# A change to a kernel

A Trainium2 kernel in raw Bass. Each change is traced through the code before it is run; then its result is given, and at the end why.

## The inputs

From the reference program:

~~~python
kernel_name = 'mk_gnn_ffn_d1_gnn_r32_df2a62'
~~~

The reference program's inputs, by name, type and shape:

~~~text
x: float32 [3125, 256]
src: int32 [50000]
dst: int32 [50000]
edge_type_3: int32 [50000]
L0_gnn_Win: float32 [256, 256]
L0_gnn_b_in: float32 [256]
L0_gnn_Wq: float32 [3, 256, 256]
L0_gnn_bq: float32 [3, 256]
L0_gnn_Wk: float32 [3, 256, 256]
L0_gnn_bk: float32 [3, 256]
L0_gnn_Wv: float32 [3, 256, 256]
L0_gnn_bv: float32 [3, 256]
L0_gnn_Eemb: float32 [3, 3, 256]
L0_gnn_Wo: float32 [3, 256, 256]
L0_gnn_bo: float32 [3, 256]
L0_gnn_ln_g: float32 [3, 256]
L0_gnn_ln_b: float32 [3, 256]
L0_gnn_W1: float32 [256, 256]
L0_gnn_b1: float32 [256]
L0_gnn_W2: float32 [256, 256]
L0_gnn_b2: float32 [256]
L0_ffn_Wr: float32 [256, 8]
L0_ffn_br: float32 [8]
L0_ffn_ln_g: float32 [8, 256]
L0_ffn_ln_b: float32 [8, 256]
L0_ffn_W1: float32 [8, 256, 1024]
L0_ffn_b1: float32 [8, 1024]
L0_ffn_W2: float32 [8, 1024, 256]
L0_ffn_b2: float32 [8, 256]
~~~

## The kernel

This version passes the check below. Parts that the changes do not touch are left out, as marked.

~~~python
from collections import namedtuple
from contextlib import ExitStack
import numpy as np
import concourse.bass as bass
from concourse import mybir
ALU = mybir.AluOpType
ACT = mybir.ActivationFunctionType
AX = mybir.AxisListType
F32 = mybir.dt.float32
BF16 = mybir.dt.bfloat16
I32 = mybir.dt.int32
ds = bass.ds
P = 128
N, D, H, DH, E, L = 3125, 256, 4, 64, 50000, 3
NT = -(-N // P)
NP = NT * P
G = 5
NG = NT // G
W = 16
NW = NP // W
EC = -(-E // P)
EF = E // P
ER = E - EF * P
CH = 13
NCH = EF // CH
UB = 4
TURN = 4
# ... lines 28 to 33 stand in the diff
EPS = 1e-5
X = 8
HID = 1024
HC = HID // P
# ... lines 38 to 41 left out
assert NT % G == 0 and EF % (2 * CH) == 0 and ET >= (E + -(-N // W) * (P - 1)) // P
KN = 2 * G + 1
NOB = -(-(ET // TG) // 8)
# ... lines 45 to 48 left out
def build(nc, A, out):
    ctx = ExitStack()
    with ctx:
        def sb(name, shape, dt=F32):
            return ctx.enter_context(nc.sbuf_tensor(name, shape, dt))
# ... lines 54 to 58 left out
        kv_d = dram("kv_d", [NP, 2 * D])
        rec_d = dram("rec_d", [P * ET, 2], I32)
        wid_d = dram("wid_d", [P * 5], I32)
        ident = sb("ident", [P, P])
# ... lines 63 to 65 left out
        iotab = sb("iotab", [P, NW], BF16)
        tileid = sb("tileid", [P, 5])
        maskc = sb("maskc", [P, TG, D], BF16)
# ... lines 69 to 71 left out
        n_kv, n_qa, n_oh = TURN * UB * 2 * D, NW * W * H, ET * W // 2
        o_qa, o_oh = n_kv, n_kv + n_qa
        o_cnt = o_oh + 2 * n_oh
        arena = sb("arena", [P, o_cnt + NT * P])
# ... lines 76 to 91 stand in the diff
        early_b = early.bitcast(BF16)
        n_lo, n_code, n_win = 2 * CH * P, 2 * CH * NT * TYPES, 2 * CH * NW
        oh_lo = early_b[:, 0:n_lo].rearrange("p (b k n) -> p b k n", b=2, k=CH)
        oh_code = early_b[:, n_lo:n_lo + n_code].rearrange("p (b k n) -> p b k n", b=2, k=CH)
# ... lines 96 to 98 left out
        idx_in = early[:, at_f + 3 * EC:at_f + 6 * EC].bitcast(I32).rearrange("p (a c) -> p a c", a=3)
        sorting = arena[:, o_oh:o_oh + 4 * EC].bitcast(I32)
# ... lines 101 to 105 left out
        wt_i = sb("wt_i", [P, 2, NW], I32)
        wt_f = sb("wt_f", [P, NW])
        wt_end = sb("wt_end", [P, NW])
# ... lines 109 to 113 left out
        wid = sb("wid", [1, ET], I32)
# ... lines 115 to 121 left out
        rec = sb("rec", [P, ET, 2], I32)
        onehot = arena[:, o_oh:o_oh + n_oh].bitcast(BF16).rearrange("p (t s) -> p t s", s=W)
        ohT = arena[:, o_oh + n_oh:o_cnt].bitcast(BF16).rearrange("p (t n) -> p t n", n=P)
# ... lines 125 to 183 left out
        eid = sb("eid", [1, 64], I32)
        tokl = sb("tokl", [P, MT], I32)
        tok_s = sb("tok_s", [P, 2], I32)
        wcol = sb("wcol", [P, G, 2])
        yidx = sb("yidx", [P, G, 2], I32)
        x1_d = dram("x1_d", [NP, D])
        xn_d = dram("xn_d", [NP, D])
        tok_d = dram("tok_d", [P * MT, 1], I32)
        eid_d = dram("eid_d", [P], I32)
        y_d = dram("y_d", [P * MT, D])
        bank = [ctx.enter_context(nc.psum_tensor(f"bank{i}", [P, 512], F32)) for i in range(8)]
        bank_b = [b[:, :].bitcast(BF16) for b in bank]
        names = ("const_landed idx_landed start_ready spare fields_ready ohlo_ready ohcode_ready hist_used "
                 "hist_done hist_copied wincnt_done base_ready ohwin_ready rank_ready rank_read "
                 "slot_ready rec_blank rec_filled wid_ready wid_stored wid_landed rec_landed onehot_ready "
                 "ranks_all code_copied oht_done oht_copied cnt_done cnt_copied chain_s chain_r slot_copied "
                 " chain_in mean_ready std_ready x0_ready xT_done xT_ready proj_done hout_ready "
# ... lines 201 to 207 stand in the diff
                 "m_idx m_xT_done m_xe_ready m_h_done m_h_ready m_y_done m_y_ready "
                 "c_idx c_part c_out").split()
        S = namedtuple("Semaphores", names)(*[sem(n) for n in names])
        rows_landed = [sem(f"rows_landed{j}") for j in range(G)]
        rows_stored = [sem(f"rows_stored{j}") for j in range(G)]
        gathered = [sem(f"gathered{k}") for k in range(TURN * UB)]
# ... lines 214 to 218 left out
        consts = [(w_in[:, :, :], A.win), (b_in[:, :], A.b_in), (ident[:, :], A.c_ident), (identb[:, :], A.c_identb),
                  (below[:, :], A.c_below), (notbelow[:, :], A.c_notbelow), (selq, A.c_selq),
                  (iotab[:, :], A.c_iota), (tileid[:, :], A.c_tileid), (maskc[:, :, :], A.c_mask),
# ... lines 222 to 225 left out
        late = [(wf1, A.wf1), (wf2, A.wf2), (bf2, A.bf2), (scan0, A.c_scan0), (w2r, A.w2)]
        layer_weights = [(wq[:, :, :], A.wq), (bq[:, :], A.bq), (wkv[:, :, :], A.wkv), (bkv[:, :], A.bkv),
                         (wo[:, :, :], A.wo), (eeT[:, :, :], A.eeT), (bo4[:, :], A.bo4), (lng[:, :], A.lng), (lnb[:, :], A.lnb)]
        def hold(eng, s, value):
            eng.wait_ge(s, value)
            eng.sem_inc(S.spare, 1)
# ... lines 232 to 236 left out
        def _(sp):
# ... lines 238 to 241 left out
            sp.dma_start(rec_d.rearrange("(p t) x -> p t x", p=P), rec[:, :, :]).then_inc(S.rec_filled, 16)
# ... lines 243 to 257 left out
            sp.dma_start(wid[:, :], wid_d[0:ET].rearrange("(a t) -> a t", a=1)).then_inc(S.wid_landed, 16)
# ... lines 259 to 267 left out
            def q_stores(l, i):
                for j in range(G):
                    n = i * G + j
                    hold(sp, S.kvp_ready, l * NT + n + 3)
                    sp.dma_start(kv_d[rows(n), :], kvout[:, j, :]).then_inc(kvo_stored[j], 16)
            def q_phase(l):
                for j in range(G):
                    hold(sp, h_stored[j], (l + 1) * NG * 16 + 16)
                for dst, src in layer_weights:
                    sp.dma_start(dst, src[ds(l, 1)].squeeze(0) if not isinstance(l, int) else src[l]).then_inc(S.wl_landed, 16)
# ... lines 278 to 295 left out
            sp.dma_start(rec[:, :, :], rec_d.rearrange("(p t) x -> p t x", p=P)).then_inc(S.rec_landed, 16)
# ... lines 297 to 302 left out
            sp.wait_ge(S.sums_copied, (L + 1) * NT)
# ... lines 304 to 333 left out
            def w1_load(m, p, r):
                sp.dma_start(w1s[:, p, :], A.pack[ds(sp.snap(sreg[r]), 1)].squeeze(0)).then_inc(m_w1_landed[p], 16)
# ... lines 336 to 338 left out
            def m_turn(i, last):
                if not last:
                    sp.load(sreg, eid[0:1, ds(i * 2 + 2, 2)])
                for p in range(2):
# ... lines 343 to 346 left out
                    sp.dma_start(y_d[ds(m * P, P), :], hout[:, p, :]).then_inc(y_stored[p], 16)
# ... lines 348 to 361 left out
            with nc.sync.Fori(1, NG) as i:
# ... lines 363 to 365 left out
            for j in range(G):
                sp.wait_ge(rows_stored[j], NG * 48 + 32)
        @block.gpsimd
        def _(pool):
# ... lines 370 to 376 stand in the diff
            for j in range(G):
                pool.sem_inc(rows_stored[j], 32)
            for p in range(2):
                pool.sem_inc(y_stored[p], 16)
            for j in range(G):
                pool.sem_inc(h_stored[j], 16)
                pool.sem_inc(kvo_stored[j], 16)
            pool.sem_inc(S.start_ready, 1)
            pool.wait_ge(S.const_landed, 16 * nconst)
            pool.wait_ge(S.fields_ready, 1)
            def one_hot_code(c, b, k0, n):
                hold(pool, S.hist_used, c + 1)
                pool.tensor_copy(code_s[:, b, 0:n], code_f[:, ds(k0, n)]).then_inc(S.code_copied, 1)
# ... lines 390 to 399 left out
            def scatter(c, b, k0, n, r):
                hold(pool, S.slot_ready, c + 1)
                pool.tensor_copy(slot_s[:, b, 0:n], slot_all[:, ds(k0, n)]).then_inc(S.slot_copied, 1)
                pool.tensor_copy(pay_s[:, b, 0:n, :], pay[:, ds(k0, n), :]).then_inc(S.slot_copied, 1)
                hold(pool, S.slot_copied, 2 * c + 2)
                for k in range(n):
                    pool.indirect_dma_start(
                        rec_d, bass.IndirectOffsetOnAxis(slot_s[0:r, b, k:k + 1], 0), pay_s[0:r, b, k, :], None,
# ... lines 408 to 410 left out
            with nc.gpsimd.Fori(1, NCH // 2) as i:
# ... lines 412 to 416 left out
            pool.wait_ge(S.rec_landed, 16)
            def e_phase(l):
                hold(pool, S.sums_copied, (l + 1) * NT)
                pool.memset(acc, 0.0).then_inc(S.sums_zeroed, 1)
# ... lines 421 to 436 stand in the diff
                    for j in range(G):
                        n = i * G + j
                        hold(pool, S.upd_done, l * NT + n + 1)
                        pool.tensor_copy(cnt_s[:, j, :], cntT[:, ds(n, 1), :].squeeze(1)).then_inc(S.cnts_ready, 1)
            with nc.gpsimd.Fori(0, L - 1) as l:
# ... lines 442 to 448 left out
            for t in range(NT):
                r = min(P, N - t * P)
                for k in range(2):
                    pool.indirect_dma_start(
                        tok_d, bass.IndirectOffsetOnAxis(tok_at[0:r, 2, k, t:t + 1], 0), tokid[0:r, t:t + 1], None,
                    ).then_inc(S.tok_scattered, 16)
            pool.wait_ge(S.tokl_landed, 16)
            def m_gather(m, p):
                pool.tensor_copy(tok_s[:, p:p + 1], tokl[:, ds(m, 1)]).then_inc(S.m_idx, 1)
                hold(pool, S.m_idx, m + 1)
                pool.indirect_dma_start(xin[:, p, :], None, xn_d, bass.IndirectOffsetOnAxis(tok_s[:, p:p + 1], 0),
                                        ).then_inc(gathered[G + p], 16)
# ... lines 461 to 468 left out
            with nc.gpsimd.Fori(0, NG) as i:
                hold(pool, S.c_out, i * G + G)
                pool.tensor_copy(yidx[:, :, :], slot2[:, :, ds(i * G, G)].rearrange("p k t -> p t k")).then_inc(S.c_idx, 1)
                pool.tensor_copy(wcol[:, :, :], cols[:, 6:8, ds(i * G, G)].rearrange("p k t -> p t k")).then_inc(S.c_idx, 1)
                hold(pool, S.c_idx, 2 * i + 2)
                for j in range(G):
                    for k in range(2):
                        pool.indirect_dma_start(
                            (zb if k == 0 else xnb)[:, j, :], None, y_d, bass.IndirectOffsetOnAxis(yidx[:, j, k:k + 1], 0),
                        ).then_inc(gathered[j], 16)
        @block.vector
# ... lines 480 to 486 stand in the diff
                ins.then_inc(S.chain_s, 1)
                dve.wait_ge(S.chain_s, cs[0])
            dve.wait_ge(S.idx_landed, 16)
            src, dst, typ = idx_in[:, 0, :], idx_in[:, 1, :], idx_in[:, 2, :]
            link(dve.tensor_scalar(tmp_i, src, 7, None, ALU.arith_shift_right))
            link(dve.scalar_tensor_tensor(out=code_f, in0=tmp_i, scalar=float(TYPES), in1=typ,
                                          op0=ALU.mult, op1=ALU.add))
# ... lines 494 to 497 left out
            link(dve.tensor_scalar(tmp_i, src, W - 1, None, ALU.bitwise_and))
# ... lines 499 to 519 left out
            dve.sem_inc(S.hist_copied, 1)
# ... lines 521 to 527 left out
            dve.tensor_tensor(wt_base[:, 1, :], wt_base[:, 0, :], bank[3][:, 0:NW], ALU.add).then_inc(S.base_ready, 1)
# ... lines 529 to 531 left out
            dve.tensor_scalar(wid_i[:, :], wid_f[:, :], -1.0, None, ALU.add).then_inc(S.wid_ready, 1)
            def slots(c, b, k0, n):
# ... lines 534 to 551 left out
                dve.scalar_tensor_tensor(out=slot_all[:, ds(k0, n)], in0=rank_i[:, 1, 0:n], scalar=float(ET),
                                         in1=rank_i[:, 2, 0:n], op0=ALU.mult, op1=ALU.add).then_inc(S.slot_ready, 1)
# ... lines 554 to 558 left out
            def normalise(src, landed, chain, m, std_ready, dst, done):
# ... lines 560 to 566 left out
                dve.reciprocal(rs[:, :], sd[:, :]).then_inc(chain, 1)
                hold(dve, chain, m * KN + KN)
                for j in range(G):
                    dve.tensor_scalar(dst[:, j, :], src[:, j, :], mv[:, j, 0:1], rs[:, j:j + 1],
                                      ALU.subtract, ALU.mult).then_inc(done, 1)
            with nc.vector.Fori(0, NG) as i:
                normalise(xin, lambda j: hold(dve, rows_landed[j], (i + 1) * 16), S.chain_in, i, S.std_ready, x0, S.x0_ready)
                for j in range(G):
# ... lines 575 to 577 left out
                    dve.tensor_tensor(hout[:, j, :], bank[j][:, 0:D], b_in[:, :], ALU.add).then_inc(S.hout_ready, 1)
            def q_phase(l):
                hold(dve, S.wl_landed, (l + 1) * 16 * NWL)
                dve.tensor_scalar(bq8[:, :], bq[:, :], 1.0 / 8.0, None, ALU.mult).then_inc(S.bias_ready, 1)
                with nc.vector.Fori(0, NG) as i:
                    for j in range(G):
                        n = l * NT + i * G + j
                        hold(dve, S.kvp_done, n + 1)
# ... lines 586 to 638 stand in the diff
                dve.tensor_tensor(eewo[:, :], bank[7][0:TYPES, 0:D], bo4[:, :], ALU.add).then_inc(S.ee_ready, 1)
                with nc.vector.Fori(0, NG) as i:
                    for j in range(G):
                        n = l * NT + i * G + j
                        hold(dve, rows_landed[j], (NG * (2 + 2 * l) + i + 1) * 16)
                        hold(dve, S.upd_done, n + 1 + G)
                        dve.tensor_tensor(x0[:, j, :], bank[j][:, 0:D], xin[:, j, :], ALU.add).then_inc(S.h_u, 1)
                    hold(dve, S.h_u, (l * NG + i + 1) * G + G)
                    normalise(x0, lambda j: None, S.chain_u, l * NG + i, S.std_u, x0, S.x0_u)
                    for j in range(G):
                        n = l * NT + i * G + j
                        dve.wait_ge(S.x0_u, n + 1)
                        dve.tensor_tensor(x0[:, j, :], x0[:, j, :], lng[:, :], ALU.mult).then_inc(S.mean_u, 1)
                    for j in range(G):
                        n = l * NT + i * G + j
                        dve.wait_ge(S.mean_u, n + 1)
                        dve.tensor_tensor(x0[:, j, :], x0[:, j, :], lnb[:, :], ALU.add).then_inc(S.mean_ready, 1)
# ... lines 656 to 661 left out
            dve.wait_ge(S.rec_landed, 16)
            for c in range(4):
                n = ET // 4
                t = rec[:, c * n:(c + 1) * n, 1]
# ... lines 666 to 672 stand in the diff
                e_phase(l)
                u_phase(l)
                q_phase(l + 1)
            e_phase(L - 1)
            u_phase(L - 1)
            dve.wait_ge(S.w2_landed, 16 * len(late))
            with nc.vector.Fori(0, NG) as i:
                normalise(xo, lambda j: hold(dve, rows_landed[j], ROWS_F + (i + 1) * 32), S.chain_f, 3 * i, S.f_std, x0, S.f_x0)
                hold(dve, S.f_x0, (i + 1) * G)
                dve.tensor_tensor(x0, x0, xo, ALU.add).then_inc(S.f_xs, 1)
                hold(dve, S.f_xs, i + 2)
                dve.tensor_tensor(x0, x0, bf2[:, :].unsqueeze(1).to_broadcast([P, G, D]), ALU.add).then_inc(S.chain_y, 1)
                hold(dve, S.chain_y, i + 1)
                for j in range(G):
                    hold(dve, S.f_adj_done, i * G + j + 1)
                    hold(dve, rows_stored[j], (i + 1) * 32)
                    dve.tensor_tensor(hout[:, j, :], bank[j][:, 0:D], x0[:, j, :], ALU.add).then_inc(S.f_x1, 1)
# ... lines 690 to 692 left out
                dve.tensor_tensor(lg[:, ds(i * G, G), :], bank[5][:, 0:G * X].rearrange("p (j e) -> p j e", e=X),
                                  brw[:, :].unsqueeze(1).to_broadcast([P, G, X]), ALU.add).then_inc(S.f_lg_ready, 1)
# ... lines 695 to 707 left out
            dve.tensor_tensor(t1, lg[:, :, :], wide(tot), ALU.subtract).then_inc(S.r_exp, 1)
# ... lines 709 to 736 left out
            dve.sem_inc(S.r_occ, 1)
# ... lines 738 to 756 left out
            dve.scalar_tensor_tensor(out=tok_at[:, 2], in0=tok_at[:, 0], scalar=float(MT), in1=tok_at[:, 1],
                                     op0=ALU.mult, op1=ALU.add).then_inc(S.r_slots, 1)
            with nc.vector.Fori(0, MT // 2) as i:
                for p in range(2):
# ... lines 761 to 763 left out
                    dve.tensor_tensor(hout[:, p, :], bank[5 + p][:, 0:D], w1s[:, p, PACK - D:PACK], ALU.add).then_inc(S.m_y_ready, 1)
            dve.sem_inc(S.c_out, G)
            with nc.vector.Fori(0, NG) as i:
                for j in range(G):
# ... lines 768 to 770 left out
                    dve.scalar_tensor_tensor(out=x0[:, j, :], in0=zb[:, j, :], scalar=wcol[:, j, 0:1], in1=xo[:, j, :],
                                             op0=ALU.mult, op1=ALU.add).then_inc(S.c_part, 1)
                for j in range(G):
# ... lines 774 to 776 left out
                    dve.scalar_tensor_tensor(out=xin[:, j, :], in0=xnb[:, j, :], scalar=wcol[:, j, 1:2], in1=x0[:, j, :],
                                             op0=ALU.mult, op1=ALU.add).then_inc(S.c_out, 1)
        @block.scalar
        def _(act):
            for c in range(7):
                n = min(4, NT - 4 * c)
                act.wait_ge(S.cnt_done, c + 1)
                act.activation(cntT[:, 4 * c:4 * c + n, :], bank[6 + c % 2][0:TYPES, 0:n * P].rearrange("p (t n) -> p t n", n=P),
                               ACT.Copy).then_inc(S.cnt_copied, 1)
            with nc.scalar.Fori(0, NG) as i:
                hold(act, S.chain_in, i * KN + 2 * G)
                act.activation(sd[:, :], mv[:, :, 1], ACT.Sqrt, bias=epsc[:, :]).then_inc(S.std_ready, 1)
                for j in range(G):
                    n = i * G + j
                    hold(act, S.xT_done, n + 1)
                    act.activation(xT[:, j, :, :], bank[j][:, D:2 * D].rearrange("p (c n) -> p c n", n=P),
                                   ACT.Copy).then_inc(S.xT_ready, 1)
            def q_phase(l):
                hold(act, S.bias_ready, l + 1)
                with nc.scalar.Fori(0, NG) as i:
                    for j in range(G):
                        n = l * NT + i * G + j
                        hold(act, S.hT_done, n + 1 + G)
                        act.activation(xT[:, j, :, :], bank[j][:, 0:D].rearrange("p (c n) -> p c n", n=P),
                                       ACT.Copy).then_inc(S.hT_ready, 1)
                    for j in range(G):
                        n = l * NT + i * G + j
                        hold(act, S.q_done, n + 1)
                        for h in range(H):
                            r = (h % 2) * DH
                            ins = act.activation(
                                qt[:, ds((i * G + j) * (P // W), P // W), :].rearrange("p w (s h) -> p w s h", h=H)[:, :, :, h],
                                bank[j][r:r + DH, D + (h // 2) * P:D + (h // 2 + 1) * P].rearrange("p (w s) -> p w s", s=W),
# ... lines 810 to 839 stand in the diff
                    for j in range(G):
                        for r in range(2):
                            ins = act.activation(
                                aggT[r * DH:(r + 1) * DH, j, :, :].rearrange("p c (w s) -> p c w s", s=W),
                                acc[:, ds((i * G + j) * (P // W), P // W), :].rearrange("p w (s c r) -> p c w s r", c=KC, r=2)[:, :, :, :, r],
                                ACT.Copy)
                        ins.then_inc(S.sums_copied, 1)
                    hold(act, S.chain_u, (l * NG + i) * KN + 2 * G)
                    act.activation(sd[:, :], mv[:, :, 1], ACT.Sqrt, bias=epsc[:, :]).then_inc(S.std_u, 1)
            q_phase(0)
            for c in range(NOB):
                act.wait_ge(S.oht_done, c + 1)
# ... lines 852 to 858 stand in the diff
                e_phase(l)
                u_phase(l)
                q_phase(l + 1)
            e_phase(L - 1)
            u_phase(L - 1)
            with nc.scalar.Fori(0, NG) as i:
                def turned(done, off, to, ready):
                    for j in range(G):
                        hold(act, done, i * G + j + 1 + off)
                        act.activation(to[:, j, :, :], bank[j][:, 0:D].rearrange("p (c n) -> p c n", n=P), ACT.Copy).then_inc(ready, 1)
# ... lines 869 to 879 left out
                for j in range(G):
                    hold(act, S.f_zT_done, i * G + j + 1)
                    act.activation(xT[:, j, :, :], bank[j][:, D:2 * D].rearrange("p (c n) -> p c n", n=P), ACT.Copy).then_inc(S.f_zT_ready, 1)
                std(2)
            act.wait_ge(S.r_exp, 1)
            act.activation(small(0), small(1), ACT.Exp).then_inc(S.r_exped, 1)
# ... lines 886 to 911 left out
        def _(pe):
            pe.wait_ge(S.const_landed, 16 * nconst)
            pe.wait_ge(S.start_ready, 1)
            mm = pe.matmul
# ... lines 916 to 946 left out
            def ranks(c, b, n):
                pe.wait_ge(S.ohwin_ready, c + 1)
                def after(k):
# ... lines 950 to 952 left out
                for k in range(n):
                    mm(bank[4 + k % 2][:, 0:NW], below[:, :], oh_win[:, b, k, :],
                       start=False, stop=False, skip_group_check=True).then_inc(S.rank_ready, 1)
# ... lines 956 to 975 left out
            def q_phase(l):
                hold(pe, S.wl_landed, (l + 1) * 16 * NWL)
                with nc.tensor.Fori(0, NG) as i:
                    for j in range(G):
# ... lines 980 to 982 left out
                        for c in range(KC):
                            ins = pe.transpose(bank[j][:, c * P:(c + 1) * P], xin[:, j, c * P:(c + 1) * P], ident[:, :])
                        ins.then_inc(S.hT_done, 1)
                    for j in range(G):
                        n = l * NT + i * G + j
                        pe.wait_ge(S.hT_ready, n + 1)
                        for a in range(KC):
                            for c in range(KC):
                                ins = mm(bank[j][:, D + a * P:D + (a + 1) * P], wq[:, c, a * P:(a + 1) * P], xT[:, j, c, :],
                                         start=(c == 0), stop=(c == KC - 1), skip_group_check=True)
                        ins.then_inc(S.q_done, 1)
                        pe.wait_ge(S.kvp_ready, n + 1)
                        for c in range(KC):
                            ins = mm(bank[5 + j % 3][:, :], xT[:, j, c, :], wkv[:, c, :], start=(c == 0), stop=(c == KC - 1))
# ... lines 997 to 1040 stand in the diff
                    ins = mm(bank[7][0:TYPES, 0:D], eeT[:, c, :], wo[:, c, :], start=(c == 0), stop=(c == KC - 1))
                ins.then_inc(S.ee_done, 1)
                hold(pe, S.ee_ready, l + 1)
                with nc.tensor.Fori(0, NG) as i:
                    for j in range(G):
                        n = l * NT + i * G + j
                        pe.wait_ge(S.sums_copied, n + 1 + NT)
                        pe.wait_ge(S.cnts_ready, n + 1)
                        pe.wait_ge(S.h_u, n + 1)
                        for c in range(KC):
                            mm(bank[j][:, 0:D], aggT[:, j, c, :], wo[:, c, :], start=(c == 0), stop=False)
                        mm(bank[j][:, 0:D], cnt_s[:, j, :], eewo[:, :], start=False, stop=True).then_inc(S.upd_done, 1)
# ... lines 1053 to 1069 left out
            pe.wait_ge(S.w2_landed, 16 * len(late))
            with nc.tensor.Fori(0, NG) as i:
# ... lines 1072 to 1093 left out
                for j in range(G):
                    pe.wait_ge(S.f_zT_ready, i * G + j + 1)
                    for c in range(KC):
                        ins = mm(bank[5][:, j * X:(j + 1) * X], xT[:, j, c, :], wr[:, c, :], start=(c == 0), stop=(c == KC - 1),
                                 skip_group_check=True)
# ... lines 1099 to 1104 left out
            mm(bank[6][:, 256:256 + X], onesb[:, :], oex[:, 1, :, NT - 1], start=False, stop=True,
               skip_group_check=True).then_inc(S.r_rank, 1)
            def hidden(i, p):
                m = 2 * i + p
                pe.wait_ge(gathered[G + p], (L * NTURN + i + 1) * 16)
# ... lines 1110 to 1138 left out
def constants():
    bf = mybir.dt.np(BF16)
    r = np.arange(P)
    before = (r[:, None] < r[None, :])
# ... lines 1143 to 1208 left out
~~~

## The check

Each version is built for the chip and then run in the instruction-level simulator with its race detector on. The run must end, and the outputs must be finite and agree with the reference within bounds. A version can fail by a data race, a semaphore race, a deadlock, NaN or inf, wrong values, a read of memory that it has not written, or a refusal by the build. The simulator fills memory that was never written with NaN and refuses most reads of bytes that still belong to an earlier tile.

## Change 1, to the kernel above

~~~diff
--- before.py
+++ after.py
@@ -28,6 +28,9 @@
 ET = -(-(E // P + -(-N // W)) // (UB * TURN)) * UB * TURN
 NB = ET // UB
 NTURN = NB // TURN
+TILES = TURN * UB
+PAIRS = TILES // 2
+LAG = 4
 TG = 8
 KC = D // P
 BIG = float(2.0 ** 100)
@@ -76,16 +79,16 @@
         qa = arena[:, o_qa:o_oh].rearrange("p (w x) -> p w x", w=NW)
         qt, acc = qa[0:DH], qa[DH:P]
         kv = arena[:, 0:n_kv].rearrange("p (b u n) -> p b u n", b=TURN, u=UB)
-        gidx = sb("gidx", [P, TURN, UB], I32)
-        kt_s = sb("kt_s", [P, 2, KC, P])
-        qbd = sb("qbd", [P, 2, P])
+        gidx = sb("gidx", [P, 2, TILES // 2], I32)
+        kt_s = sb("kt_s", [P, 2, 2, KC, P])
+        qbd = sb("qbd", [P, 4, 2, P])
         sc = sb("sc", [P, 2, UB, H, H])
         mx = sb("mx", [P, 2, UB, H])
         sx = sb("sx", [P, 2, UB, H, H])
         ex = sb("ex", [P, 2, UB, H, H])
         sm = sb("sm", [P, 2, UB, H])
         rc = sb("rc", [P, 2, UB, H])
-        at = sb("at", [P, 2, UB, H, H])
+        at_s = sb("at_s", [P, 2, UB, H, H])
         att = sb("att", [P, 2, UB, W, H, H])
         selq = arena[:, o_cnt:o_cnt + P // W * P].rearrange("p (q n) -> p q n", q=P // W)
         early = arena[:, 0:n_kv]
@@ -201,7 +204,7 @@
                  "wl_landed bias_ready  hT_done hT_ready q_done q_ready kvp_done kvp_ready "
                  "ee_done ee_ready sums_zeroed sums_copied  "
                  "idx_ready kT_done kT_ready score_done score_read exp_in exp_out att_ready chain_e chain_a "
-                 "agg_done edges_all  cnts_ready upd_done chain_u mean_u std_u x0_u h_u  "
+                 "agg_done sums_read edges_all  cnts_ready upd_done chain_u mean_u std_u x0_u h_u  "
                  "f_hT_done f_xT_ready f_u_done f_r_ready f_adj_done chain_f f_std f_x0 f_xs chain_y f_x1 f_z f_xn f_zT_done "
                  "f_zT_ready f_lg_done f_lg_ready r_exp r_exped chain_x r_occ r_rank r_slots w2_landed tok_blank "
                  "tok_filled tok_scattered eid_stored eid_landed tokl_landed "
@@ -370,7 +373,8 @@
             pool.memset(rec[:, :, 0:1], 0).then_inc(S.rec_blank, 1)
             pool.memset(rec[:, :, 1:2], W).then_inc(S.rec_blank, 1)
             for s, k in ((S.hist_used, 2), (S.x0_ready, G), (S.hT_done, G), (S.q_ready, G), (S.kvp_ready, 2),
-                         (S.sums_copied, NT), (S.agg_done, TURN), (S.upd_done, G), (S.h_u, G), (S.score_read, 4)):
+                         (S.sums_copied, NT), (S.agg_done, PAIRS), (S.upd_done, G), (S.h_u, G), (S.score_read, 4),
+                         (S.att_ready, LAG), (S.sums_read, 2 * LAG)):
                 pool.sem_inc(s, k)
             for s, k in ((S.f_hT_done, G), (S.f_xs, 1), (S.c_part, G), (S.m_y_done, 2)):
                 pool.sem_inc(s, k)
@@ -421,16 +425,37 @@
                 hold(pool, S.sums_zeroed, l + 1)
                 for j in range(G):
                     hold(pool, kvo_stored[j], (l + 1) * NG * 16 + 16)
-                with nc.gpsimd.Fori(0, NTURN) as i:
-                    for b in range(TURN):
-                        n = l * NB + i * TURN + b
-                        hold(pool, S.agg_done, n + 1)
-                        pool.tensor_copy(gidx[:, b, :], rec[:, ds((i * TURN + b) * UB, UB), 0]).then_inc(S.idx_ready, 1)
-                        hold(pool, S.idx_ready, n + 1)
-                        for u in range(UB):
+                HT, HP = TILES // 2, PAIRS // 2
+                def indices(i, h):
+                    pool.tensor_copy(gidx[:, h, :], rec[:, ds(i * TILES + h * HT, HT), 0]).then_inc(S.idx_ready, 1)
+                def half(n, h, after):
+                    pool.wait_ge(S.idx_ready, pool.snap(n * 2 + h + 1))
+                    for p in range(h * HP, (h + 1) * HP):
+                        pool.wait_ge(S.agg_done, after[p])
+                        for t in (2 * p, 2 * p + 1):
                             pool.indirect_dma_start(
-                                kv[:, b, u, :], None, kv_d, bass.IndirectOffsetOnAxis(gidx[:, b, u:u + 1], 0),
-                            ).then_inc(gathered[b * UB + u], 16)
+                                kv[:, t // UB, t % UB, :], None, kv_d, bass.IndirectOffsetOnAxis(gidx[:, h, t - h * HT:t - h * HT + 1], 0),
+                            ).then_inc(gathered[t], 16)
+                def landed(h, value):
+                    for t in range(h * HT, (h + 1) * HT):
+                        pool.wait_ge(gathered[t], value)
+                indices(0, 0)
+                with nc.gpsimd.Fori(0, NTURN - 1) as i:
+                    n = l * NTURN + i
+                    after = [pool.snap(n * PAIRS + p + 1) for p in range(PAIRS)]
+                    before = pool.snap(n * 16)
+                    landed(1, before)
+                    indices(i, 1)
+                    half(n, 0, after)
+                    landed(0, pool.snap(n * 16 + 16))
+                    indices(i + 1, 0)
+                    half(n, 1, after)
+                n = l * NTURN + NTURN - 1
+                after = [pool.snap(n * PAIRS + p + 1) for p in range(PAIRS)]
+                landed(1, pool.snap(n * 16))
+                indices(NTURN - 1, 1)
+                half(n, 0, after)
+                half(n, 1, after)
             def u_phase(l):
                 hold(pool, S.edges_all, l + 1)
                 with nc.gpsimd.Fori(0, NG) as i:
@@ -480,7 +505,7 @@
         def _(dve):
             dve.memset(epsc[:, :], EPS).then_inc(S.chain_s, 1)
             dve.memset(wt_one[:, :], 1.0).then_inc(S.chain_s, 1)
-            dve.memset(qbd[:, :, :], 0.0).then_inc(S.chain_s, 1)
+            dve.memset(qbd[:, :, :, :], 0.0).then_inc(S.chain_s, 1)
             cs = [3]
             def link(ins):
                 cs[0] += 1
@@ -586,53 +611,74 @@
                         hold(dve, kvo_stored[j], (l * NG + i + 1) * 16)
                         dve.tensor_tensor(kvout[:, j, :], bank[5 + j % 3][:, :], bkv[:, :], ALU.add).then_inc(S.kvp_ready, 1)
             KE = 4
-            def softmax(l, i, b, first):
-                n = l * NB + i * TURN + b
-                p, q = b % 2, (b % 2) * 2
-                c = n * KE
-                dve.wait_ge(S.score_done, n + 1)
-                for h2 in range(2):
-                    dve.tensor_reduce(
-                        sc[:, p, 2 * h2:2 * h2 + 2], bank[q + h2][:, :].rearrange("p (t g s h) -> p t h g s", t=2, g=H, s=W),
-                        AX.X, ALU.max).then_inc(S.score_read, 1)
-                dve.wait_ge(S.score_read, 2 * n + 6)
-                dve.tensor_reduce(mx[:, p], sc[:, p], AX.X, ALU.max).then_inc(S.chain_e, 1)
-                dve.wait_ge(S.chain_e, c + 1)
-                dve.tensor_tensor(sx[:, p], sc[:, p], mx[:, p].unsqueeze(3).to_broadcast([P, UB, H, H]),
-                                  ALU.subtract).then_inc(S.exp_in, 1)
-                if not first:
-                    sums(l, i * TURN + b - 2, p)
-                dve.wait_ge(S.exp_out, n + 1)
-                dve.reduce_sum(sm[:, p], ex[:, p], AX.X).then_inc(S.chain_e, 1)
-                dve.wait_ge(S.chain_e, c + 2)
-                dve.reciprocal(rc[:, p], sm[:, p]).then_inc(S.chain_e, 1)
-                dve.wait_ge(S.chain_e, c + 3)
-                dve.tensor_tensor(at[:, p], ex[:, p], rc[:, p].unsqueeze(3).to_broadcast([P, UB, H, H]),
-                                  ALU.mult).then_inc(S.chain_e, 1)
-                dve.wait_ge(S.chain_e, c + 4)
-                dve.tensor_tensor(
-                    att[:, p].rearrange("p t s h g -> p t s (h g)"),
-                    at[:, p].rearrange("p t h g -> p t (h g)").unsqueeze(2).to_broadcast([P, UB, W, H * H]),
-                    onehot[:, ds((i * TURN + b) * UB, UB), :].unsqueeze(3).to_broadcast([P, UB, W, H * H]),
-                    ALU.mult).then_inc(S.att_ready, 1)
-            def sums(l, m, p):
-                n = l * NB + m
-                dve.load(wreg, wid[0:1, ds(m * UB, UB)])
-                dve.wait_ge(S.agg_done, n + 1 + TURN)
-                for u in range(UB):
-                    w = dve.snap(wreg[u])
-                    a = acc[:, ds(w, 1), :].squeeze(1)
-                    dve.tensor_tensor(a, bank[6 + p][0:DH, u * 64:(u + 1) * 64], a, ALU.add).then_inc(S.chain_a, 1)
-                    hold(dve, S.chain_a, n * UB + u + 1)
             def e_phase(l):
                 hold(dve, S.sums_zeroed, l + 1)
-                for b in range(TURN):
-                    softmax(l, 0, b, b < 2)
+                def best(p, at):
+                    dve.wait_ge(S.score_done, at[p])
+                    dve.tensor_reduce(
+                        sc[:, p // 2 % 2, 2 * (p % 2):2 * (p % 2) + 2], bank[p % 4][:, :].rearrange("p (t g s h) -> p t h g s", t=2, g=H, s=W),
+                        AX.X, ALU.max).then_inc(S.score_read, 1)
+                def exponents(j, n, at):
+                    q = j % 2
+                    dve.wait_ge(S.score_read, at[2 * j + 1 + 4])
+                    dve.tensor_reduce(mx[:, q], sc[:, q], AX.X, ALU.max).then_inc(S.chain_e, 1)
+                    dve.wait_ge(S.chain_e, dve.snap((n * TURN + j) * KE + 1))
+                    dve.tensor_tensor(sx[:, q], sc[:, q], mx[:, q].unsqueeze(3).to_broadcast([P, UB, H, H]),
+                                      ALU.subtract).then_inc(S.exp_in, 1)
+                def weights(i, j, n):
+                    q, c = j % 2, (n * TURN + j) * KE
+                    dve.wait_ge(S.exp_out, dve.snap(n * TURN + j + 1))
+                    dve.reduce_sum(sm[:, q], ex[:, q], AX.X).then_inc(S.chain_e, 1)
+                    dve.wait_ge(S.chain_e, dve.snap(c + 2))
+                    dve.reciprocal(rc[:, q], sm[:, q]).then_inc(S.chain_e, 1)
+                    dve.wait_ge(S.chain_e, dve.snap(c + 3))
+                    dve.tensor_tensor(at_s[:, q], ex[:, q], rc[:, q].unsqueeze(3).to_broadcast([P, UB, H, H]),
+                                      ALU.mult).then_inc(S.chain_e, 1)
+                    dve.wait_ge(S.chain_e, dve.snap(c + 4))
+                    dve.tensor_tensor(
+                        att[:, q].rearrange("p t s h g -> p t s (h g)"),
+                        at_s[:, q].rearrange("p t h g -> p t (h g)").unsqueeze(2).to_broadcast([P, UB, W, H * H]),
+                        onehot[:, ds((i * TURN + j) * UB, UB), :].unsqueeze(3).to_broadcast([P, UB, W, H * H]),
+                        ALU.mult).then_inc(S.att_ready, 2)
+                def windows(i):
+                    dve.load(wreg, wid[0:1, ds(i * TILES, TILES)])
+                def sums(n, p, done):
+                    dve.wait_ge(S.agg_done, done)
+                    for u in range(2):
+                        w = dve.snap(wreg[2 * p + u], min_val=0, max_val=NW - 1)
+                        a = acc[:, ds(w, 1), :].squeeze(1)
+                        for r in range(2):
+                            k = (n * PAIRS + p) * 4 + 2 * u + r
+                            c = ((p % 2) * 2 + u) * P + r * DH
+                            if u or r:
+                                dve.wait_ge(S.chain_a, dve.snap(k))
+                            ins = dve.tensor_tensor(a, bank[6 + p // 2 % 2][r * DH:(r + 1) * DH, c:c + DH], a, ALU.add)
+                            ins.then_inc(S.chain_a, 1)
+                    dve.wait_ge(S.chain_a, dve.snap((n * PAIRS + p) * 4 + 4))
+                    dve.sem_inc(S.sums_read, 1)
+                def turn(i, first):
+                    n = l * NTURN + i
+                    at = [dve.snap(n * PAIRS + p + 1) for p in range(PAIRS + LAG)]
+                    def late(p):
+                        if p >= LAG:
+                            if p == LAG:
+                                windows(i)
+                            sums(n, p - LAG, at[p + PAIRS - LAG])
+                        elif not first:
+                            sums(n - 1, p + PAIRS - LAG, at[p + PAIRS - LAG])
+                    for j in range(TURN):
+                        best(2 * j, at)
+                        late(2 * j)
+                        best(2 * j + 1, at)
+                        exponents(j, n, at)
+                        late(2 * j + 1)
+                        weights(i, j, n)
+                turn(0, True)
                 with nc.vector.Fori(1, NTURN) as i:
-                    for b in range(TURN):
-                        softmax(l, i, b, False)
-                sums(l, NB - 2, 0)
-                sums(l, NB - 1, 1)
+                    turn(i, False)
+                n = l * NTURN + NTURN - 1
+                for p in range(PAIRS - LAG, PAIRS):
+                    sums(n, p, dve.snap(n * PAIRS + p + 1 + PAIRS))
                 dve.sem_inc(S.edges_all, 1)
             def u_phase(l):
                 hold(dve, S.ee_done, l + 1)
@@ -666,7 +712,7 @@
                 dve.tensor_tensor(onehot[:, c * n:(c + 1) * n, :],
                                   iotab[:, 0:W].unsqueeze(1).to_broadcast([P, n, W]),
                                   t.unsqueeze(2).to_broadcast([P, n, W]), ALU.is_equal).then_inc(S.onehot_ready, 1)
-            wreg = [dve.alloc_register(f"wv{u}") for u in range(UB)]
+            wreg = [dve.alloc_register(f"wv{u}") for u in range(TILES)]
             dve.wait_ge(S.wid_landed, 16)
             dve.wait_ge(S.onehot_ready, 4)
             with nc.vector.Fori(0, L - 1) as l:
@@ -810,30 +856,38 @@
                                 ACT.Identity, bias=bq8[r:r + DH, h // 2:h // 2 + 1], scale=0.125)
                         ins.then_inc(S.q_ready, 1)
             def e_phase(l):
-                def tiles(i, b, us):
-                    for u in us:
-                        t = l * ET + (i * TURN + b) * UB + u
-                        hold(act, S.kT_done, t + 1)
-                        act.activation(kt_s[:, u % 2, :, :], bank[4 + u % 2][:, 0:D].rearrange("p (c n) -> p c n", n=P), ACT.Copy)
-                        w = act.snap(areg[u])
+                def queries(p):
+                    for u in range(2):
+                        w = act.snap(areg[2 * p + u], min_val=0, max_val=NW - 1)
                         q = qt[:, ds(w, 1), :].squeeze(1)
-                        act.activation(qbd[0:DH, u % 2, 0:64], q, ACT.Copy)
-                        act.activation(qbd[DH:P, u % 2, 64:128], q, ACT.Copy).then_inc(S.kT_ready, 1)
-                def exps(n, p):
-                    hold(act, S.exp_in, n + 1)
-                    act.activation(ex[:, p], sx[:, p], ACT.Exp).then_inc(S.exp_out, 1)
-                def batch(i, b, first):
-                    act.load(areg, wid[0:1, ds((i * TURN + b) * UB, UB)])
-                    tiles(i, b, (0, 1))
-                    if not first:
-                        exps(l * NB + i * TURN + b - 1, (b + 1) % 2)
-                    tiles(i, b, (2, 3))
-                for b in range(TURN):
-                    batch(0, b, b == 0)
-                with nc.scalar.Fori(1, NTURN) as i:
-                    for b in range(TURN):
-                        batch(i, b, False)
-                exps(l * NB + NB - 1, 1)
+                        act.activation(qbd[0:DH, p % 4, u, 0:64], q, ACT.Copy)
+                        act.activation(qbd[DH:P, p % 4, u, 64:128], q, ACT.Copy)
+                def keys(p, at):
+                    act.wait_ge(S.kT_done, at[p])
+                    act.activation(kt_s[:, p % 2], bank[4 + p % 2][:, :].rearrange("p (u c n) -> p u c n", u=2, n=P),
+                                   ACT.Copy).then_inc(S.kT_ready, 1)
+                def exps(n, j):
+                    act.wait_ge(S.exp_in, act.snap(n * TURN + j + 1))
+                    act.activation(ex[:, j % 2], sx[:, j % 2], ACT.Exp).then_inc(S.exp_out, 1)
+                def turn(i, first, last):
+                    n = l * NTURN + i
+                    at = [act.snap(n * PAIRS + p + 1) for p in range(PAIRS)]
+                    for p in range(PAIRS):
+                        keys(p, at)
+                        if p + 1 < PAIRS:
+                            queries(p + 1)
+                        elif not last:
+                            act.load(areg, wid[0:1, ds((i + 1) * TILES, TILES)])
+                            queries(0)
+                        if p % 2 == 0 and (p or not first):
+                            exps(n if p else n - 1, (p // 2 - 1) % TURN)
+                act.load(areg, wid[0:1, 0:TILES])
+                queries(0)
+                turn(0, True, False)
+                with nc.scalar.Fori(1, NTURN - 1) as i:
+                    turn(i, False, False)
+                turn(NTURN - 1, False, True)
+                exps(l * NTURN + NTURN - 1, TURN - 1)
             def u_phase(l):
                 hold(act, S.edges_all, l + 1)
                 with nc.scalar.Fori(0, NG) as i:
@@ -852,7 +906,7 @@
                 n = min(8, ET // TG - 8 * c)
                 act.activation(ohT[:, 8 * c:8 * c + n, :], bank_b[c % 2][:, 0:n * P].rearrange("p (t n) -> p t n", n=P),
                                ACT.Copy).then_inc(S.oht_copied, 1)
-            areg = [act.alloc_register(f"wa{u}") for u in range(UB)]
+            areg = [act.alloc_register(f"wa{u}") for u in range(TILES)]
             act.wait_ge(S.wid_landed, 16)
             act.wait_ge(S.chain_s, 3)
             with nc.scalar.Fori(0, L - 1) as l:
@@ -997,44 +1051,57 @@
                         ins.then_inc(S.kvp_done, 1)
                 hold(pe, S.q_ready, (l + 1) * NT + G)
             def e_phase(l):
-                def scores(i, b):
-                    n = l * NB + i * TURN + b
-                    def turn_keys(u):
-                        t = n * UB + u
-                        pe.wait_ge(gathered[b * UB + u], (l * NTURN + i + 1) * 16)
+                def keys(p, landed):
+                    for t in (2 * p, 2 * p + 1):
+                        pe.wait_ge(gathered[t], landed)
                         for c in range(KC):
-                            ins = pe.transpose(bank[4 + u % 2][:, c * P:(c + 1) * P], kv[:, b, u, c * P:(c + 1) * P], ident[:, :])
-                        ins.then_inc(S.kT_done, 1)
-                    turn_keys(0)
-                    for u in range(UB):
-                        if u + 1 < UB:
-                            turn_keys(u + 1)
-                        bk = bank[2 * (b % 2) + u // 2][:, (u % 2) * D:(u % 2 + 1) * D]
-                        pe.wait_ge(S.score_read, 2 * n + 1 + u // 2)
-                        mm(bk, ohT[:, ds(i * 2 + b // 2, 1), :].squeeze(1), maskc[:, (b % 2) * UB + u, :],
-                           start=True, stop=False, skip_group_check=True)
-                        pe.wait_ge(S.kT_ready, n * UB + u + 1)
+                            o = (t % 2) * D + c * P
+                            ins = pe.transpose(bank[4 + p % 2][:, o:o + P], kv[:, t // UB, t % UB, c * P:(c + 1) * P], ident[:, :])
+                    ins.then_inc(S.kT_done, 1)
+                def scores(i, p, at):
+                    bk = bank[p % 4]
+                    pe.wait_ge(S.score_read, at[p])
+                    mm(bk[:, :], ohT[:, ds(i * 2 + p // 4, 1), :].squeeze(1),
+                       maskc[:, 2 * (p % 4):2 * (p % 4) + 2, :].rearrange("p t n -> p (t n)"),
+                       start=True, stop=False, skip_group_check=True)
+                    pe.wait_ge(S.kT_ready, at[p])
+                    for u in range(2):
                         for c in range(KC):
-                            ins = mm(bk[:, c * P:(c + 1) * P], kt_s[:, u % 2, c, :], qbd[:, u % 2, :],
+                            o = u * D + c * P
+                            ins = mm(bk[:, o:o + P], kt_s[:, p % 2, u, c, :], qbd[:, p % 4, u, :],
                                      start=False, stop=(c == KC - 1), skip_group_check=True)
                     ins.then_inc(S.score_done, 1)
-                def aggregate(n, b):
-                    pe.wait_ge(S.att_ready, n + 1)
-                    for u in range(UB):
-                        for g in range(H):
-                            ins = mm(bank[6 + b % 2][0:DH, u * 64:(u + 1) * 64], kv[:, b, u, D + g * DH:D + (g + 1) * DH],
-                                     att[:, b % 2, u, :, :, g].rearrange("p s h -> p (s h)"),
-                                     start=(g == 0), stop=(g == H - 1), skip_group_check=True)
+                def aggregate(p, weights, read):
+                    if p % 2 == 0:
+                        pe.wait_ge(S.att_ready, weights)
+                    pe.wait_ge(S.sums_read, read)
+                    for t in (2 * p, 2 * p + 1):
+                        b, u = t // UB, t % UB
+                        for g in range(0, H, 2):
+                            ins = mm(bank[6 + p // 2 % 2][:, u * P:(u + 1) * P], kv[:, b, u, D + g * DH:D + (g + 2) * DH],
+                                     att[:, b % 2, u, :, :, g:g + 2].rearrange("p s h g -> p g (s h)"),
+                                     start=(g == 0), stop=(g == H - 2), skip_group_check=True)
                     ins.then_inc(S.agg_done, 1)
-                for b in range(TURN):
-                    scores(0, b)
-                    if b:
-                        aggregate(l * NB + b - 1, b - 1)
-                with nc.tensor.Fori(1, NTURN) as i:
-                    for b in range(TURN):
-                        scores(i, b)
-                        aggregate(l * NB + i * TURN + b - 1, (b - 1) % TURN)
-                aggregate(l * NB + NB - 1, TURN - 1)
+                def turn(i, first, last):
+                    n = l * NTURN + i
+                    at = [pe.snap(n * PAIRS + p + 1) for p in range(PAIRS)]
+                    here, ahead = pe.snap(n * 16 + 16), pe.snap(n * 16 + 32)
+                    for p in range(PAIRS):
+                        if p + 1 < PAIRS:
+                            keys(p + 1, here)
+                        elif not last:
+                            keys(0, ahead)
+                        if p >= LAG or not first:
+                            aggregate((p - LAG) % PAIRS, at[p + 1 - p % 2], at[p])
+                        scores(i, p, at)
+                keys(0, pe.snap(l * NTURN * 16 + 16))
+                turn(0, True, False)
+                with nc.tensor.Fori(1, NTURN - 1) as i:
+                    turn(i, False, False)
+                turn(NTURN - 1, False, True)
+                n = l * NTURN + NTURN
+                for p in range(LAG):
+                    aggregate(PAIRS - LAG + p, pe.snap(n * PAIRS + p + 2), pe.snap(n * PAIRS + p + 1))
             def u_phase(l):
                 hold(pe, S.edges_all, l + 1)
                 for c in range(KC):
~~~

### Trace

1. Hunks in order.
- Constants: `TILES`=16, `PAIRS`=8, `LAG`=4.
- Shapes: `gidx` [P,2,8], `kt_s` [P,2,2,KC,P], `qbd` [P,4,2,P]; `at` renamed `at_s`.
- New semaphore `sums_read`.
- Seeds: `agg_done` 8, `att_ready` 4, `sums_read` 8; `score_read` stays 4.
- Pool `e_phase`: gathers by halves, waits on `gathered`, `idx_ready`, `agg_done`.
- DVE memset of the wider `qbd`.
- DVE `e_phase`: `best`, `exponents`, `weights`, `sums`; banks 0-3, 6-7, `acc`.
- `wreg`: 16 registers.
- ACT `e_phase`: `keys`, `queries`, `exps`; banks 4-5, `kt_s`, `qbd`.
- `areg`: 16 registers.
- PE `e_phase`: `keys`, `scores`, `aggregate` per pair; aggregate output now on 128 partitions.

2. Sizes. E//P=390, ceil(3125/16)=196, sum 586, so ET=592, NB=148, NTURN=37. Let g = n*8+p be the global pair. `kt_s` grows 2 KiB and `qbd` 3 KiB per partition. The SBUF total cannot be formed from the printed lines.

3. Pool gathers. Is `kv` for pair g overwritten while the PE still reads it? The wait is `agg_done >= n*8+p+1` with seed 8, so aggregate g-8 is complete. For g=8 the value 9 means one aggregate, that of pair 0. The transposes of pair g-8 precede that aggregate on the PE. The Trainium skill, "TensorE: Matmul & The Clock Gate", states that matmuls complete in program order, and a transpose is a matmul, so both readers are covered.
`gidx[:, h]` is rewritten only after `landed(h, ...)`. `indices(0, 0)` of layer l+1 has no such wait, but `edges_all` in pool's `u_phase` follows the last aggregates, which followed the gathers. `idx_ready` gets two increments per turn, h=0 first, so `n*2+h+1` names the right copy, which closes this.

4. PE order in turn n, step p: `keys(p+1)`, `aggregate(g-4)`, `scores(g)`. Does `keys(g+1)` overwrite bank 4+(g+1)%2 while ACT copies pair g-1 out of it? `scores(g-1)` waited `kT_ready >= g`, which is that very copy. In the other direction, ACT writes `kt_s[:, p%2]` for g after `kT_done >= g+1`. The PE issues `keys(g)` after `scores(g-2)`, the previous reader of that slot, so completion order covers it.

5. `qbd` slots. ACT writes slot (g+1)%4 after `keys(g)`, which follows `scores(g-2)` and therefore `scores(g-3)`, the last reader of the slot. The PE reads slot g%4 after `kT_ready >= g+1`, carried by the activation issued after `queries(g)` on the same FIFO queue. The zero blocks come from the widened memset, held by `act.wait_ge(S.chain_s, 3)`.

6. Score banks. `scores(g)` waits `score_read >= g+1` with seed 4, so `best(g-4)` has left bank g%4. One mask matmul with `start=True` fills all 512 columns, and the four others add. `exponents` waits `at[2*j+5]` = n*8+2j+6, which is 4 + (g+1) for g = n*8+2j+1. The largest index is 11 in a list of 12.

7. `att_ready`. Seed 4, plus 2 per batch J = n*4+j. At even p the PE aggregates pair g-4 in batch (g-4)/2 and waits `at[p+1]` = g+2 = 4 + 2*((g-4)/2+1). At g=4 this is 6, met by batch 0. The tail values `n*PAIRS+p+2` with n=37 give 298 and 300 for batches 146 and 147, which need 4+2*147 and 4+2*148. `att[:, q]` is rewritten for batch J after `late(2j+1)` waited for aggregate 2J-3, the second pair of batch J-2.

8. `sums` counts. `done` = `at[p+4]` = g+5 = 8 + (g-4) + 1, the aggregate of pair g-4. `chain_a` gains 4 per pair, 32 per turn, and every pair is summed, so k matches. The first add of a pair follows the `chain_a` wait that ends the previous pair. `windows(i)` reloads at p=4, after the old ids served pairs 4-7 of the previous turn.

9. `sums_read` and banks 6-7. Pair m is aggregated into bank 6+(m//2)%2 at columns u*128, u = t%4. Pairs 0,1 share bank 6, pairs 2,3 bank 7, pairs 4,5 bank 6. The aggregate of m=g-4 waits `at[p]` = m+5 with seed 8, so m-3 sums are done, up to pair m-4. That covers the same columns. Does it cover the bank? Aggregate 4 writes bank 6 columns 0:256 on 128 partitions after `sums(0)` only, while `sums(1)` reads bank 6 columns 256:512.
- Aggregate 4 (g=8) also waits `att_ready` for batch 2. DVE runs `weights` of batch 2 after `late(5)` = `sums(1)`, so even pairs are ordered.
- Odd pairs: aggregate 1 (g=5) writes columns 256:512 of bank 6. `sums(0)`, at `late(4)`, needs only `agg_done >= 9` and reads columns 0:256 of bank 6.
- The PE runs aggregate 0, `scores(4)`, `keys(6)`, aggregate 1. Its wait `sums_read >= 6` is met by the seed. DVE runs `best(4)`, which waits `scores(4)`, and then `sums(0)` at once.
- So aggregate 1 and the four adds of `sums(0)` are released by the same event, and nothing orders them. The same holds at a middle trip: aggregate 101 waits for sums up to 97, not 100.
The Trainium skill, "PSUM — Partial Sum Buffer", states that a TensorE write and a VectorE read in one bank and quadrant collide even on disjoint columns. Both touch all four quadrants. The `start=True` matmul clears bits only, so the data of pair 0 would survive, but the conflict stands on every even-odd pair. The removed code gave a whole batch its own bank behind one `agg_done`.

10. Operands of `sums`. `a` lies in `acc` on partitions 64-127, and the PSUM input starts at partition 0 or 64. There is one PSUM input and one SBUF input, so the rule on two SBUF inputs does not apply.

11. Values of the aggregate. The output rows are (g parity r, d) and the columns are (g', s, h). The diagonal block for r has rows r*64 and columns r*64, as `c` selects. Accumulating g=0 and g=2 covers all four heads. The moving operand `p g (s h)` merges s (step 16) and h (step 4, count 4), which is legal, with 128 columns.

12. Deadlock. The PE's `keys(0, ahead)` at p=7 needs the next turn's pair 0 gather, which needs aggregate n*8, done at p=4. Aggregate g-4 needs batch (g-4)/2, which needs scores up to g-3 and the exp that ACT issues after `keys(g-2)`; all come earlier. The pool's waits follow the same direction. No cycle appears.

13. Registers. DVE holds 16 `wreg`, 12 `at` and many snaps, and ACT holds 16 plus 8. The Trainium skill does not say how many registers an engine has, so no finding rests on this.

14. Weighing. Counts, seeds and values close. One fault remains: the unordered PE write of an odd pair and DVE read of the preceding even pair in bank 6 or 7, present from pair 1 of layer 0 onward. A build refusal over registers or space would come earlier but is not shown by any printed line. The forecast is a data race as a PSUM bank conflict.

Verdict before the run: it fails with a data race (chance of passing: 22 in 100).

### Result

The version failed with a data race.

~~~text
PsumBankConflict: PSUM bank conflict (core 0): DVE READ(bank6) and the earlier PE WRITE(bank6) both use PSUM bank 6, partitions 0-31, and nothing orders them: the earlier instruction is PE instruction #1655 and engine DVE is only synchronized with PE instructions through #1647.
Prior Instruction I-8926 :  PE Matmult out=[dt.float32@bank6_set+384:[[512, 128], [1, 128]]] in=[dt.float32@att_set+770:[[2048, 128], [1, 2], [4, 64]], dt.float32@arena_set+1920:[[33664, 128], [1, 128]]] start_tensor_calc=False stop_tensor_calc=True tile_size=(128, 128) tile_position=(0, 0)  update:S[agg_done]++1
Current Instruction I-3262 : DVE TensorTensor out=[dt.float32@arena_set:R[DVE_tmp_3269][[33664, 64], [1, 64]]] in=[dt.float32@bank6_set:[[512, 64], [1, 64]], dt.float32@arena_set:R[DVE_tmp_3269][[33664, 64], [1, 64]]] op=AluOpType.add  update:S[chain_a]++1
~~~

## Trying a fix

Step 9 found this. I-8926 is the last matmul of `aggregate(1)`, PE instruction #1655, writing columns 384:512. I-3262 is the first add of `sums(0)`, reading columns 0:64 of bank 6, with DVE synchronized only through #1647. Each even pair must wait for its odd partner's `agg_done`.

~~~diff
--- before.py
+++ after.py
@@ -664,7 +664,7 @@
                             if p == LAG:
                                 windows(i)
-                            sums(n, p - LAG, at[p + PAIRS - LAG])
+                            sums(n, p - LAG, at[(p | 1) + PAIRS - LAG])
                         elif not first:
-                            sums(n - 1, p + PAIRS - LAG, at[p + PAIRS - LAG])
+                            sums(n - 1, p + PAIRS - LAG, at[(p | 1) + PAIRS - LAG])
                     for j in range(TURN):
                         best(2 * j, at)
@@ -679,5 +679,5 @@
                 n = l * NTURN + NTURN - 1
                 for p in range(PAIRS - LAG, PAIRS):
-                    sums(n, p, dve.snap(n * PAIRS + p + 1 + PAIRS))
+                    sums(n, p, dve.snap(n * PAIRS + (p | 1) + 1 + PAIRS))
                 dve.sem_inc(S.edges_all, 1)
             def u_phase(l):
~~~

Both pairs of a bank are now written before either is read; `att_ready` still holds the next even write behind the odd sums. The largest index is 11 of 12. The odd aggregate needs only older sums, and its preceding `keys` only older aggregates, so no deadlock appears. The main remaining risk is a hidden fault in later layers, where ACT's `queries(0)` runs before any `kT_done` wait. Chance of passing: 80 in 100.

The patched version passed the check.

The run confirms that making even pairs wait for their odd partner's `agg_done` removes the conflict, and shows no fault behind it, the feared `queries(0)` included; the patched version was not run on a chip. This cures the fault. It gives up the overlap of an even pair's adds with its partner's aggregate, while the pair-wise increments stay. The tail's edit was not run alone.

## Why change 1 failed

The Trainium skill, "PSUM — Partial Sum Buffer", gives the deciding rule: a TensorE write and a VectorE read in one bank and quadrant collide even on disjoint columns, with status 1004 and wrong reads. On a chip the fault shows whenever the two overlap in time. Before the change a whole batch had one bank behind one `agg_done`.

The trace in hindsight. Step 9 decided it, and the run bore it out. The doubts of steps 2 and 13, SBUF space and register count, rested on unprinted facts; the build accepted the kernel, which settles both. The trace named no second fault, and the patched version met none in the check.

To carry over. When a change splits a PSUM accumulation into smaller units with separate completion increments, list which units share a bank. Check that each PE write is ordered against every access by another engine to the same bank and 32-partition quadrant, whatever the columns.
